# A change to a kernel

A Trainium2 kernel in raw Bass for eight cores. Each change is traced through the code before it is run; then its result is given, and at the end why.

## The inputs

From the reference program:

~~~python
kernel_name = 'mk_conv_preact_d2_conv_nhwc192_r2_f5de6b'
~~~

The reference program's inputs, by name, type and shape, before any split over the cores:

~~~text
x: float32 [16, 32, 32, 96]
L0_conv_Wq: float32 [96, 8, 32]
L0_conv_bq: float32 [8, 32]
L0_conv_Wk: float32 [98, 8, 32]
L0_conv_bk: float32 [8, 32]
L0_conv_Wv: float32 [98, 8, 32]
L0_conv_bv: float32 [8, 32]
L0_conv_Wo: float32 [8, 32, 96]
L0_conv_bo: float32 [96]
L1_conv_A: float32 [96, 96]
L1_conv_Bv: float32 [96]
L1_conv_Cv: float32 [96]
L1_conv_Dv: float32 [96]
L1_conv_res_scale: float32 [1]
~~~

## The kernel

This version passes the check below. Parts that the changes do not touch are left out, as marked.

~~~python
import concourse.bass as bass
from concourse import mybir
from contextlib import ExitStack
def after(eng, semaphore, count):
    if count > 0:
        eng.wait_ge(semaphore, count)
def scan_pieces(chunks, length, groups, ends_first):
    pieces, place, last = [], {}, length - 1
    def piece(name, powers, c0, c1, j, shift, src_j, *needs):
        place[name] = len(pieces)
        pieces.append((powers, c0, c1, j, shift, src_j, max([place[n] + 1 for n in needs], default=0)))
    def inside(c):
        return f"inside{next(n for n, (c0, c1) in enumerate(groups) if c0 <= c < c1)}.{last}"
    def end(c, powers):
        before = inside(0) if c == 1 else f"end{c - 1}"
        piece(f"end{c}", powers, c, c + 1, length - len(powers), 1, last, before, *([inside(c)] if inside(c) in place else []))
    for j in range(1, length):
        for n, (c0, c1) in enumerate(groups):
            if ends_first and (j, n) == (last, len(groups) - 1):
                end(1, [length])
            piece(f"inside{n}.{j}", [1], c0, c1, j, 0, j - 1, *([f"inside{n}.{j - 1}"] if j > 1 else []))
    for c in range(1, chunks):
# ... lines 23 to 31 left out
def pieces_through(pieces, chunk):
    return max(n for n, p in enumerate(pieces) if p[1] <= chunk < p[2]) + 1
def conv_attention_scan(nc, ins, out, shape, heads, depth, groups):
    B, H, W, C = shape
    f32 = mybir.dt.float32
    ALU, ACT, AX = mybir.AluOpType, mybir.ActivationFunctionType, mybir.AxisListType
    P = 128
    N_TOK = H * W
    HP, WP = H + 2, W + 2
    BR, BC = 4, 8
    KR, KC = BR + 2, BC + 2
    NB, NQ, NK, KPAD = W // BC, BR * BC, KR * KC, 64
    STRIPS = H // BR
    SLOTS = B * STRIPS
    HG = heads // 2
    QC = NB * NQ
    CA = C + 3
    NSEQ = H + W + 2
    CHUNK = 4
    CHUNKS = H // CHUNK
    HALF = H // 2
    MEMBERS = C // groups
    NJ = N_TOK // P
    K_ROWS = [[(0, 6), (6, 8), (14, 10), (24, 10)], [(0, 10), (10, 12), (22, 12)]]
    VALUE_BUFS = 3
    V_ROWS, V_PAIRS = [(0, 12), (12, 24), (24, HP)], NB // 2
    V_KEYS = KC * max(r1 - r0 for r0, r1 in V_ROWS)
    WIN_SLOTS = [-1, 0, 3, 7, 8, 10]
    V_SLOTS = [0, 1, 1, 2, 4, 5, 7, 8, 9, 10, 11, 12]
    EPS, SCALE = 1e-5, float(depth) ** -0.5
    PADS = 2
# ... lines 63 to 66 left out
    PLACES = ("early", "mid", "late", "end")
    JOBS = {(-1, n): job for n, job in enumerate([("XT", 0, 0), ("XT", 0, 1), ("G1", 0), ("K", 0, 0, 0), ("K", 0, 0, 1)])}
# ... lines 69 to 73 left out
    ORDER = sorted(JOBS, key=lambda at: (at[0], PLACES.index(at[1]) if at[0] >= 0 else at[1]))
    def drained_by_act(job):
        return job[0] == "XT" or (job[0] == "K" and job[3] == 0)
    def done_at(job):
        return [JOBS[at] for at in ORDER].index(job) + 1
    def drains_to(job):
        return sum(drained_by_act(JOBS[at]) == drained_by_act(job) for at in ORDER[:done_at(job)])
    ctx = ExitStack()
    with ctx:
        def sb(name, dims, dt=f32):
            return ctx.enter_context(nc.sbuf_tensor(name, dims, dt))
        def pb(name, banks=1):
            return ctx.enter_context(nc.psum_tensor(name, [P, 512 * banks], f32))
        def sem(name):
            return ctx.enter_context(nc.semaphore(name))
        fixed_in = sb("fixed_in", [P, P + KPAD])
        ident = fixed_in[:, 0:P]
# ... lines 91 to 105 left out
        POWER = {1: A1, 2: A2, 3: A3, 4: A4}
# ... lines 107 to 109 left out
        by_token = sb("by_token", [P, 2, NJ * C])
# ... lines 111 to 118 left out
        DS = depth + 1
# ... lines 120 to 127 left out
        x1 = sb("x1", [C, 2, N_TOK])
# ... lines 129 to 131 left out
        mean2 = gn2[:, :, 0:1]
        blank = sb("blank", [P, P])
        minus_half = sb("minus_half", [C, 1])
        s_bv = sb("s_bv", [C, 2, 1])
        b_bv = sb("b_bv", [C, 2, 1])
        s_dr = sb("s_dr", [C, 2, 1])
        state = sb("state", [C, 2, CHUNKS, CHUNK, NSEQ])
        gain = sb("gain", [C, 2, 2])
        direct = sb("direct", [C, 2, 2, H])
        weighed_lines = sb("weighed_lines", [C, 2, 2, H])
        c_diag = sb("c_diag", [C, C])
        own = sb("own", [C, 2, N_TOK])
# ... lines 144 to 147 left out
        pt_ps, op_ps, qt_ps, scan_ps, v_ps, job_ps = (pb(n) for n in ("pt_ps", "op_ps", "qt_ps", "scan_ps", "v_ps", "job_ps"))
        SCAN_BANKS = [[scan_ps], [v_ps, score_banks[0], qt_ps, score_banks[1]]]
        OUT_BANKS = [[job_ps, pt_ps], [op_ps, scan_ps]]
        LAST = SLOTS - 1
        def halves(s):
            return (0, 1) if s == LAST else (None,)
        def count(s, g):
            return s + 1 + (g or 0)
        def heads_of(g):
            return slice(0, heads) if g is None else slice(HG * g, HG * g + HG)
        def pairs_of(g):
            return range(HG) if g is None else range(HG // 2 * g, HG // 2 * (g + 1))
        def scores_of(g):
            banks = score_ps[:, :].rearrange("p (r h k) -> p r h k", r=2, k=KPAD)[:, :, 0:HG, 0:NK]
            return banks if g is None else banks[:, g:g + 1]
        def by_bank(ap, g):
            n = 2 if g is None else 1
            return ap.rearrange("p (r h) k -> p r h k", r=n)
        def pt_bank(g):
            return job_ps if g == 1 else pt_ps
        def o_bank(g):
            return op_ps if g is None else score_banks[g]
        def ot_bank(g):
            return qt_ps[:, 2 * QC:4 * QC] if g is None else pt_bank(g)
        def proj_bank(s):
            return v_ps[0:C, 0:QC] if s in (LAST - 2, LAST) else op_ps[0:C, 3 * QC:4 * QC]
        NORM_ROWS = [(0, 2 * BR + 1), (2 * BR + 1, H)]
        BANK_OF = {("XT", 0, 1): score_banks[0], ("K", 0, 0, 1): pt_ps, ("K", 0, 1, 1): scan_ps} | {("K", 1, part, 1): scan_ps for part in range(len(K_ROWS[1]))}
# ... lines 176 to 190 left out
        in_act = [sem("in_act0"), sem("in_act1")]
        scan_mm = [sem("scan_mm0"), sem("scan_mm1")]
        scan_add = [sem("scan_add0"), sem("scan_add1")]
        gain_ready = sem("gain_ready")
        own_ready = [sem("own_ready0"), sem("own_ready1")]
        down_weighed = [sem("down_weighed0"), sem("down_weighed1")]
        down_pool = [sem("down_pool0"), sem("down_pool1")]
        along_weighed, down_dve = sem("along_weighed"), sem("down_dve")
        dr2 = sem("dr2")
        line_terms = [sem("line_terms0"), sem("line_terms1")]
        lines_added = [sem("lines_added0"), sem("lines_added1")]
        last_lines, y_ready = sem("last_lines"), sem("y_ready")
        out_done, out_copied = sem("out_done"), sem("out_copied")
        tiles_done, tiles_copied = sem("tiles_done"), [sem("tiles_copied0"), sem("tiles_copied1")]
        stored = sem("stored")
        power_done, power_made = sem("power_done"), sem("power_made")
# ... lines 207 to 213 left out
        DRIFT_IN, SCAN_IN = 80, 32
# ... lines 215 to 217 left out
        def key_part(i, part, keys):
            r0, n = K_ROWS[i][part]
            return keys.rearrange("p (r w) -> p r w", w=WP)[:, r0:r0 + n, :]
        def key_bank(i, part, bank):
            n = K_ROWS[i][part][1]
            return bank[:, 0:n * WP].rearrange("p (r w) -> p r w", w=WP)
        def value_parts(s):
            i, n = divmod(s, STRIPS)
            parts = [(len(V_ROWS) * i + g, max(r0, BR * n), min(r1, BR * n + KR)) for g, (r0, r1) in enumerate(V_ROWS)]
            return [p for p in parts if p[1] < p[2]]
        def loads_of(s):
            return 16 * sum(2 * len(value_parts(n)) for n in range(s % VALUE_BUFS, s + 1, VALUE_BUFS))
        def groups_at(slot):
            return [g for g in range(len(WIN_SLOTS)) if WIN_SLOTS[g] == slot]
        def pairs_at(slot):
            return [m for m in range(len(V_SLOTS)) if V_SLOTS[m] == slot]
        def drained(job):
            return act_drained if drained_by_act(job) else dve_drained
        def by_head(scores):
            return scores.rearrange("p (h k) -> p h k", k=KPAD)
        def pair_at(j):
            return 2 * (j % 2) + j // 2
        def columns(i, t0, t1):
            return state[:, i].rearrange("c a j n -> c (a j) n")[:, t0:t1, 0:W]
        def rows(i, t0, t1):
            return state[:, i].rearrange("c a j n -> c (a j) n")[:, t0:t1, W:W + H]
        def diagonal(i, k):
            return state[:, i].rearrange("c a j n -> c (a j) n")[:, :, W + H + k]
        DOWN_CHUNKS = [[(0, 4), (4, 8)], [(0, 2), (2, 4), (4, 6)]]
        LAST_CHUNKS = (6, 8)
        LINE_CHUNKS = [(0, 3), (3, 6), (6, 8)]
        TILES = N_TOK // P
        def diagonals(i):
            return state[:, i].rearrange("c a j n -> c n (a j)")[:, W + H:W + H + 2]
        LINES = [slice(0, (W + 1) * (H - 1) + 1, W + 1), slice(W - 1, (W - 1) * H + 1, W - 1)]
        SCAN_GROUPS = [(0, 2), (2, 5), (5, 8)]
        PIECES = [scan_pieces(CHUNKS, CHUNK, [(0, 4), (4, 8)], False), scan_pieces(CHUNKS, CHUNK, SCAN_GROUPS, True)]
        SCAN_FROM = SLOTS - 4
        SCAN_AT = [(SCAN_FROM, 4)] + [(SLOTS - 3, k) for k in range(1, 4)] + [(SLOTS - 2, k) for k in range(4)] + [(LAST, 2)]
        TAIL_PIECES = range(len(SCAN_AT), len(PIECES[0]))
        NORM2_SLOT = STRIPS + 2
        def pieces_at(s, k):
            return [SCAN_AT.index((s, k))] if (s, k) in SCAN_AT else []
        def scan_bank(i, p):
            powers_, c0, c1 = PIECES[i][p][:3]
            bank, n = SCAN_BANKS[i][p % len(SCAN_BANKS[i])], (c1 - c0) * len(powers_)
            return bank[0:C, 0:n * NSEQ].rearrange("c (a j n) -> c a j n", j=len(powers_), n=NSEQ)
        ROUNDS = [[(T1, None, A1)], [(A2, T1, A1), (T2, A1, T1)], [(A3, T1, A2), (A4, T2, A2)]]
        POWER_SLOT = 3
        block = ctx.enter_context(nc.Block())
        def line_part(k, c0, c1):
            first, step = LINES[k].start, LINES[k].step
            return slice(first + step * CHUNK * c0, first + step * (CHUNK * c1 - 1) + 1, step)
        def chunk_rows(c0, c1):
            return slice(W * CHUNK * c0, W * CHUNK * c1)
        def down(i, c0, c1):
            return columns(i, CHUNK * c0, CHUNK * c1)
        def along(i, c0, c1):
            return rows(i, CHUNK * c0, CHUNK * c1).rearrange("c w h -> c h w")
        def by_rows(ap):
            return ap.rearrange("c (h q j) -> c h q j", q=W // NJ, j=NJ)
        def y_half(u):
            n = NJ // 2
            return y_cm[:, :].rearrange("c j (h q) -> c h q j", q=W // NJ)[:, :, :, n * u:n * u + n]
        def half_of(ap, u):
            n = NJ // 2
            return by_rows(ap)[:, :, :, n * u:n * u + n]
        @block.sync
        def _(sp):
            sp.dma_start(ident, ins["constants"][:, 0:P]).then_inc(norm_in, 16)
            half = slice(NJ // 2 * C, NJ * C)
            sp.dma_start(by_token[:, 0, half], x_v[0][:, half]).then_inc(x_halves[1], 16)
            sp.dma_start(weights[:, :, :].rearrange("c k n -> c (k n)"), ins["weights"]).then_inc(weights_in, 16)
            sp.dma_start(xp[C:CA, 0, :], ins["pos_k"]).then_inc(pos_in[0], 16)
            for r in range(2):
                sp.dma_start(wv_rows[:, P * r:P * r + P].rearrange("c (g n) -> c g n", g=2), ins["rows"][:, 0:heads * depth].rearrange("c (g r n) -> c r g n", g=2, r=2)[:, r])\
                    .then_inc(drift_in, 16)
            sp.dma_start(pos, ins["rows"][:, heads * depth:]).then_inc(drift_in, 16)
            for hg in range(2):
                sp.dma_start(wo[2 * depth * hg:2 * depth * (hg + 1)], ins["wo"].rearrange("(r n) (g c) -> n g r c", r=2, g=2)[:, hg]).then_inc(drift_in, 16)
            sp.dma_start(fixed_in[:, P:], ins["constants"][:, P:]).then_inc(mask_in, 16)
            sp.dma_start(vecs[:, :], ins["vectors"]).then_inc(scan_in, 16)
            sp.dma_start(powers[:, A1, :], ins["A"]).then_inc(scan_in, 16)
            sp.dma_start(by_token[:, 1, :], x_v[1]).then_inc(x_loaded, 16)
            sp.dma_start(xp[C:CA, 1, :], ins["pos_k"]).then_inc(pos_in[1], 16)
            def load_values(s):
                after(sp, pv_done, s - VALUE_BUFS + 1)
                for g, r0, r1 in value_parts(s):
                    sp.wait_ge(v_ready, V_PAIRS * (g + 1))
                    n, first = divmod(s, STRIPS)[1], V_ROWS[g % len(V_ROWS)][0]
                    dst, src = KC * (r0 - BR * n), KC * (r0 - first)
                    for e in range(2):
                        sp.dma_start(v_sb[KPAD * e + dst:KPAD * e + dst + KC * (r1 - r0), s % VALUE_BUFS, :, e].rearrange("k b j d -> k b (j d)"),
                                     v_tok[src:src + KC * (r1 - r0), g % 2, :, e].rearrange("k b j d -> k b (j d)")).then_inc(v_loaded[s % VALUE_BUFS], 16)
            sp.wait_ge(values_zeroed, 1)
            sp.wait_ge(ones_made, 1)
            for s in range(SLOTS):
                load_values(s)
            for u in range(2):
                sp.wait_ge(out_copied, u + 1)
                half = slice(NJ // 2 * C * u, NJ // 2 * C * (u + 1))
                sp.dma_start(y_v[0][:, half], by_token[:, 0, half]).then_inc(stored, 16)
            for u in range(2):
                sp.wait_ge(tiles_copied[u], 1)
                n = TILES // 2
                sp.dma_start(y_t[1][:, n * u:n * u + n, :], by_token[:, 1, n * C * u:n * C * (u + 1)].rearrange("p (t c) -> p t c", c=C)).then_inc(stored, 16)
            sp.wait_ge(stored, 16 * 4)
        @block.tensor
        def _(pe):
# ... lines 327 to 342 left out
            def queries(s):
                i, n = divmod(s, STRIPS)
                after(pe, ot_ready, s - 3)
                pe.wait_ge(xp_ready, 2 * i + (1 if n < 2 else 2))
                src = xp_img[i][:, 1 + BR * n:1 + BR * n + BR, 1:W + 1].rearrange("p r (b c) -> p r b c", c=BC)
                for hg in range(2):
                    dst = qt_ps[:, QC * hg:QC * hg + QC].rearrange("p (b r c) -> p r b c", b=NB, c=BC)
                    done = nc.tensor.matmul(dst, wq[:, P * hg:P * hg + P], src, start=True, stop=True)
                done.then_inc(q_done, 1)
# ... lines 352 to 362 left out
            def transposes(s, g=None):
                pe.wait_ge(exped, count(s, g))
                after(pe, pt_ready, s)
                if g == 1:
                    pe.wait_ge(drained(JOBS[ORDER[-1]]), drains_to(JOBS[ORDER[-1]]))
                for j in pairs_of(g):
                    src = probs[:, s % 2, 2 * j:2 * j + 2, :].rearrange("p h k -> p (h k)")
                    done = nc.tensor.transpose(pt_bank(g)[:, P * j:P * j + P], src, ident)
                done.then_inc(transposed, 1)
# ... lines 372 to 384 left out
            def turn(s, g=None):
                pe.wait_ge(o_ready, count(s, g))
                if g is None:
                    after(pe, ot_ready, s)
                    pe.wait_ge(q_ready, min(s + 4, SLOTS))
                for half in range(2) if g is None else [g]:
                    done = nc.tensor.transpose(ot_bank(g)[:, QC * half:QC * half + QC], o_sb[:, s % 2, P * half:P * half + P], ident)
                done.then_inc(turned, 1)
# ... lines 393 to 406 left out
            def group_statistics(bank, stats):
                stats = stats[:, :, :].rearrange("c k n -> c (k n)")
                n = stats.shape[1]
                for m in range(MEMBERS):
                    done = nc.tensor.matmul(bank[0:C, n * m:n * m + n], members[:, m, :], stats, start=True, stop=True)
                return done
# ... lines 413 to 457 left out
            def scan_product(i, p):
                nb = len(SCAN_BANKS[i])
                terms, c0, c1, _, shift, src_j, needs = PIECES[i][p]
                if p == 0:
                    pe.wait_ge(power_made, len(ROUNDS))
                    pe.wait_ge(in_pool[i], 2 - i)
                if i == 0 and p < 2:
                    pe.wait_ge(in_dve[0], p + 1)
                    pe.wait_ge(in_act[0], p + 1)
                if i == 1 and p < 3:
                    pe.wait_ge(in_dve[1], p + 2)
                    pe.wait_ge(in_act[1], p + 1)
                after(pe, scan_add[i], max(needs, p - nb + 1))
                for j, power in enumerate(terms):
                    done = nc.tensor.matmul(scan_bank(i, p)[:, :, j, :], powers[:, POWER[power], :], state[:, i, c0 - shift:c1 - shift, src_j, :],
                                            start=True, stop=True)
                done.then_inc(scan_mm[i], 1)
            def out_transposes(u):
                pe.wait_ge(y_ready, u + 1)
                for j in range(NJ // 2):
                    done = nc.tensor.transpose(OUT_BANKS[0][u][:, C * j:C * j + C], y_cm[:, u * (NJ // 2) + j, :], ident[0:C, 0:C])
                done.then_inc(out_done, 1)
            def tile(t):
                return OUT_BANKS[1][2 * t // TILES][:, C * (t % (TILES // 2)):C * (t % (TILES // 2) + 1)]
            def open_tiles(u):
                nc.tensor.matmul(tile(TILES // 2 * u), blank[:, :], blank[:, 0:C], start=True, stop=False)
            def out_own(t0, t1):
                group = next(n for n, (c0, c1) in enumerate(LINE_CHUNKS) if t1 <= c1)
                pe.wait_ge(lines_added[1], 2 + 2 * min(group + 1, len(LINE_CHUNKS) - 1))
                pe.wait_ge(down_pool[1], next((n + 1 for n, (_, c1) in enumerate(DOWN_CHUNKS[1]) if t1 <= c1), len(DOWN_CHUNKS[1])))
                if t1 == TILES:
                    pe.wait_ge(last_lines, 2)
                for t in range(t0, t1):
                    done = nc.tensor.matmul(tile(t), own[:, 1, P * t:P * t + P], ident[0:C, 0:C], start=False, stop=t % (TILES // 2) == TILES // 2 - 1)
                if t1 % (TILES // 2) == 0:
                    done.then_inc(tiles_done, 1)
            def out_rows(u):
                pe.wait_ge(scan_add[1], len(PIECES[1]))
                for h in range(H // 2 * u, H // 2 * (u + 1)):
                    part = slice(W * (h % CHUNK), W * (h % CHUNK) + W)
                    nc.tensor.matmul(tile(h // CHUNK)[part], rows(1, 0, W)[:, :, h], c_diag[:, :], start=False, stop=False)
            def keep_busy(n, bank):
                for _ in range(n):
                    nc.tensor.matmul(bank[:, 0:P], blank[:, :], blank[:, :], start=True, stop=True)
# ... lines 502 to 586 left out
            scan_product(0, next(rest))
            keep_busy(4, job_ps)
            scan_product(0, next(rest))
            keep_busy(2, job_ps)
            pe.wait_ge(dr_made, 1)
            for p in range(len(PIECES[1])):
                scan_product(1, p)
                if p == 17:
                    out_transposes(0)
            pe.wait_ge(averaged2, 1)
            open_tiles(0)
            pe.wait_ge(scan_add[0], len(PIECES[0]))
            open_tiles(1)
            out_transposes(1)
            out_own(0, 3)
            out_rows(0)
            out_own(3, 4)
            out_rows(1)
            out_own(4, 6)
            out_own(6, TILES)
        @block.scalar
        def _(act):
            def windows(g):
                i, part = divmod(g, len(V_ROWS))
                r0, r1 = V_ROWS[part]
                act.wait_ge(xp_ready, 2 * i + 2)
                after(act, v_done, V_PAIRS * (g - 1))
                first = xp_img[i][:, r0:r1, 0:KC]
                src = bass.AP(tensor=first.tensor, offset=first.offset, ap=[first.ap[0], [BC, NB], [WP, r1 - r0], [1, KC]])
                nc.scalar.activation(xw[:, g % 2, :, 0:KC * (r1 - r0)].rearrange("p b (r w) -> p b r w", w=KC), src, ACT.Copy).then_inc(win_ready, 1)
            def exps(s, g=None):
                act.wait_ge(shifted, count(s, g))
                pr = probs[:, s % 2, heads_of(g), 0:NK]
                nc.scalar.activation(pr, pr, ACT.Exp, scale=SCALE).then_inc(exped, 1)
            def q_copy(s):
                after(act, scored, s - 1)
                act.wait_ge(q_done, s + 1)
                nc.scalar.activation(q_sb[:, s % 2].rearrange("p g q -> p (g q)"), qt_ps[:, 0:2 * QC], ACT.Copy).then_inc(q_ready, 1)
            def v_copy(m):
                g, pair = divmod(m, V_PAIRS)
                n = KC * (V_ROWS[g % len(V_ROWS)][1] - V_ROWS[g % len(V_ROWS)][0])
                readers = [s for s in range(SLOTS) if g - 2 in [part[0] for part in value_parts(s)]]
                for s in readers[-VALUE_BUFS:]:
                    act.wait_ge(v_loaded[s % VALUE_BUFS], loads_of(s))
                act.wait_ge(v_done, m + 1)
                nc.scalar.activation(v_tok[0:n, g % 2, 2 * pair:2 * pair + 2].rearrange("k b e j d -> k (b e j) d")[:, :, 0:depth],
                                     v_ps[0:n, :].rearrange("k (h d) -> k h d", d=depth), ACT.Copy)\
                    .then_inc(v_ready, 1)
            def pt_copy(s, g=None):
                after(act, pv_done, s - 1)
                act.wait_ge(transposed, count(s, g))
                j0, j1 = pairs_of(g)[0], pairs_of(g)[-1] + 1
                nc.scalar.activation(pt_sb[:, s % 2, j0:j1].rearrange("p j b q -> p (j b q)"), pt_bank(g)[:, P * j0:P * j1], ACT.Copy)\
                    .then_inc(pt_ready, 1)
            def ot_copy(s, g=None):
                after(act, projected, s - 1)
                act.wait_ge(turned, count(s, g))
                h0, h1 = (0, 2) if g is None else (g, g + 1)
                nc.scalar.activation(ot_sb[:, s % 2, h0:h1].rearrange("p g q -> p (g q)"), ot_bank(g)[:, QC * h0:QC * h1], ACT.Copy).then_inc(ot_ready, 1)
# ... lines 646 to 658 left out
            def job_slot(s, where):
                job = JOBS.get((s, where), ("none",))
                if job[0] not in ("XT", "K") or not drained_by_act(job):
                    return
                if job == ("XT", 1, 0):
                    act.wait_ge(xp_ready, 2)
                    act.wait_ge(res_ready, 1)
                drain_job(job)
            def scan_inputs(i, t0, t1):
                act.wait_ge(scale2, i + 1)
                tokens = x1[:, i, :].rearrange("c (h w) -> c h w", w=W)
                nc.scalar.activation(rows(i, t0, t1).rearrange("c w h -> c h w"), tokens[:, :, t0:t1], ACT.Identity, bias=b_bv[:, i, :], scale=s_bv[:, i, :])\
                    .then_inc(in_act[i], 1)
            def own_part(i):
                act.wait_ge(gain_ready, 2 * (i + 1))
                nc.scalar.activation(own[:, i, :], x1[:, i, :], ACT.Identity, bias=gain[:, i, 1:2], scale=gain[:, i, 0:1]).then_inc(own_ready[i], 1)
            def weigh_down(i, c0, c1):
                act.wait_ge(scan_add[i], pieces_through(PIECES[i], c1 - 1))
                after(act, down_pool[0], i * len(DOWN_CHUNKS[0]))
                dst = weighed[:, 0, chunk_rows(c0, c1)].rearrange("c (h w) -> c h w", w=W)
                nc.scalar.activation(dst, down(i, c0, c1), ACT.Copy, scale=cvec).then_inc(down_weighed[i], 1)
            def weigh_along(c0, c1):
                act.wait_ge(scan_add[0], pieces_through(PIECES[0], c1 - 1))
                dst = weighed[:, 1, :].rearrange("c (h w) -> c w h", w=W)[:, CHUNK * c0:CHUNK * c1, :]
                nc.scalar.activation(dst, rows(0, CHUNK * c0, CHUNK * c1), ACT.Copy, scale=cvec).then_inc(along_weighed, 1)
            def weigh_lines(i, c0, c1):
                act.wait_ge(scan_add[i], pieces_through(PIECES[i], c1 - 1))
                part = slice(CHUNK * c0, CHUNK * c1)
                nc.scalar.activation(weighed_lines[:, i, :, part], diagonals(i)[:, :, part], ACT.Copy, scale=cvec).then_inc(line_terms[i], 1)
            def out_copy(u):
                act.wait_ge(out_done, u + 1)
                n = NJ // 2 * C
                nc.scalar.activation(by_token[:, 0, u * n:u * n + n], OUT_BANKS[0][u][:, 0:n], ACT.Copy).then_inc(out_copied, 1)
            def tiles_copy():
                act.wait_ge(tiles_done, 2)
                n = TILES // 2 * C
                nc.scalar.activation(by_token[:, 1, n:2 * n], OUT_BANKS[1][1][:, 0:n], ACT.Copy).then_inc(tiles_copied[1], 1)
            half = slice(0, NJ // 2 * C)
            act.dma_start(by_token[:, 0, half], x_v[0][:, half]).then_inc(x_halves[0], 16)
            act.wait_ge(stats1_done, 1)
            drain_job(("XT", 0, 0))
# ... lines 700 to 705 left out
            act.wait_ge(drift_done, 2)
            nc.scalar.activation(drift[:, :], scan_ps[0:2, 0:C], ACT.Copy, scale=-1.0).then_inc(drift_made, 1)
            act.wait_ge(pos_in[0], 16)
            act.wait_ge(borders_zeroed, 1)
# ... lines 710 to 755 left out
            weigh_lines(0, 0, CHUNKS)
            own_part(1)
            weigh_along(*DOWN_CHUNKS[0][1])
            weigh_down(1, *DOWN_CHUNKS[1][0])
            weigh_lines(1, *LINE_CHUNKS[0])
            weigh_down(1, *DOWN_CHUNKS[1][1])
            out_copy(0)
            weigh_down(1, *DOWN_CHUNKS[1][2])
            weigh_lines(1, *LINE_CHUNKS[1])
            out_copy(1)
            tiles_copy()
        @block.vector
        def _(dve):
            def add_mask(s, g=None):
                after(dve, transposed, s - 1)
                dve.wait_ge(scored, s + 1)
                nc.vector.tensor_tensor(by_bank(probs[:, s % 2, heads_of(g), 0:NK], g), scores_of(g), by_bank(mask[:, heads_of(g)], g), ALU.add)\
                    .then_inc(masked, 1)
            def maxima(s, g=None):
                dve.wait_ge(masked, count(s, g))
                after(dve, shifted, s - 1)
                nc.vector.tensor_reduce(mx[:, s % 2, heads_of(g)], probs[:, s % 2, heads_of(g), 0:NK], AX.X, ALU.max).then_inc(maxed, 1)
            def normalize_heads(s, g=None):
                order = "p (h d) -> p h d"
                by_heads = o_bank(g)[:, 0:heads * DS].rearrange(order, d=DS)[:, heads_of(g)]
                dve.wait_ge(pv_done, count(s, g))
                nc.vector.reciprocal(rsum[:, s % 2, heads_of(g)].unsqueeze(2), by_heads[:, :, depth:DS]).then_inc(recipd, 1)
                after(dve, turned, s - 1)
                dve.wait_ge(recipd, count(s, g))
                o_heads = by_heads[:, :, 0:depth]
                nc.vector.tensor_tensor(o_sb[:, s % 2, :].rearrange(order, d=depth)[:, heads_of(g)], o_heads,
                                        rsum[:, s % 2, heads_of(g)].unsqueeze(2).broadcast_to(list(o_heads.shape)), ALU.mult).then_inc(o_ready, 1)
            def add_residual(s):
                i, n = divmod(s, STRIPS)
                if n == 0:
                    dve.wait_ge(res_ready, i + 1)
                dve.wait_ge(projected, s + 1)
                part = slice(BR * W * n, BR * W * (n + 1))
                order = "c (r b k) -> c b r k"
                nc.vector.tensor_tensor(x1[:, i, part].rearrange(order, b=NB, k=BC),
                                        proj_bank(s).rearrange("c (b r k) -> c b r k", b=NB, k=BC),
                                        x_res[:, i, part].rearrange(order, b=NB, k=BC), ALU.add).then_inc(x1_ready, 1)
            def moments2(i, k):
                n = N_TOK // STATS2
                dve.wait_ge(x1_ready, STRIPS * i + (k + 1) * STRIPS // STATS2)
                nc.vector.bn_stats(stats2[:, i, k, :], x1[:, i, n * k:n * k + n]).then_inc(stats2_done, 1)
            def group_moments(gn, bank, parts, averaged, made):
                nc.vector.bn_aggr(gn[:, 0:2], bank[0:C, 0:MEMBERS * parts * 6]).then_inc(averaged[0], 1)
                dve.wait_ge(*averaged)
                nc.vector.tensor_scalar(gn[:, 2:3], gn[:, 1:2], EPS, None, ALU.add).then_inc(made, 1)
            def normalize(i, part):
                r0, r1 = NORM_ROWS[part]
                dve.wait_ge(rstd1, i + 1)
                nc.vector.tensor_scalar(xp_img[i][0:C, 1 + r0:1 + r1, 1:W + 1], x_cm[:, W * r0:W * r1].rearrange("c (h w) -> c h w", w=W),
                                        gn1[:, 0:1], gn1[:, 3:4], ALU.subtract, ALU.mult).then_inc(xp_ready, 1)
            def drain_keys(job):
                _, i, part, hg = job
                bank = BANK_OF.get(job, job_ps)
                dve.wait_ge(job_done, done_at(job))
                r0, n = K_ROWS[i][part]
                dst = k_bd[:, i, hg, :, WP * r0:WP * (r0 + n)]
                nc.vector.tensor_tensor(dst, bank[:, 0:WP * n].unsqueeze(1).broadcast_to([P, 2, WP * n]),
                                        parity[:, :].unsqueeze(2).broadcast_to([P, 2, WP * n]), ALU.mult).then_inc(dve_drained, 1)
            def job_slot(s, where):
                job = JOBS.get((s, where), ("none",))
                if job[0] == "K" and not drained_by_act(job):
                    drain_keys(job)
                elif job[0] in ("G1", "G2"):
                    dve.wait_ge(job_done, done_at(job))
                    gn, parts, made = (gn1, 2, guarded1) if job[0] == "G1" else (gn2[:, job[1], :], STATS2, guarded2)
                    group_moments(gn, job_ps, parts, (dve_drained, drains_to(job)), made)
            def scales(i):
                gn = gn2[:, i, :]
                dve.wait_ge(dr_made, 1)
                dve.wait_ge(rstd2, i + 1)
                nc.vector.tensor_tensor(s_bv[:, i, :], gn[:, 3:4], bvec, ALU.mult)
                nc.vector.scalar_tensor_tensor(b_bv[:, i, :], gn[:, 3:4], minus_b, mean2[:, i, :], ALU.mult, ALU.mult).then_inc(scale2, 1)
            def scan_inputs(i, t0, t1):
                dve.wait_ge(scale2, i + 1)
                tokens = x1[:, i, :].rearrange("c (h w) -> c h w", w=W)
                nc.vector.tensor_scalar(columns(i, t0, t1), tokens[:, t0:t1], mean2[:, i, :], s_bv[:, i, :], ALU.subtract, ALU.mult)\
                    .then_inc(in_dve[i], 1)
            def scan_sum(i, p):
                dve.wait_ge(scan_mm[i], p + 1)
                terms, c0, c1, j = PIECES[i][p][:4]
                dst = state[:, i, c0:c1, j:j + len(terms), :]
                nc.vector.tensor_tensor(dst, dst, scan_bank(i, p), ALU.add).then_inc(scan_add[i], 1)
            def add_down(c0, c1):
                dve.wait_ge(scan_add[1], len(PIECES[1]))
                dve.wait_ge(lines_added[1], 2)
                part = own[:, 1, chunk_rows(c0, c1)].rearrange("c (h w) -> c h w", w=W)
                nc.vector.scalar_tensor_tensor(part, down(1, c0, c1), cvec, part, ALU.mult, ALU.add).then_inc(down_dve, 1)
            def add_lines(c0, c1):
                dve.wait_ge(down_dve, 1)
                for k in range(2):
                    part = own[:, 1, line_part(k, c0, c1)]
                    nc.vector.scalar_tensor_tensor(part, diagonal(1, k)[:, CHUNK * c0:CHUNK * c1], cvec, part, ALU.mult, ALU.add).then_inc(last_lines, 1)
            def tiles_copy():
                dve.wait_ge(tiles_done, 1)
                n = TILES // 2 * C
                nc.vector.tensor_copy(by_token[:, 1, 0:n], OUT_BANKS[1][0][:, 0:n]).then_inc(tiles_copied[0], 1)
            def power_copy(r):
                dve.wait_ge(power_done, r + 1)
                first, n = ROUNDS[r][0][0], len(ROUNDS[r])
                assert [x[0] for x in ROUNDS[r]] == list(range(first, first + n))
                nc.vector.tensor_copy(powers[:, first:first + n, :].rearrange("c k n -> c (k n)"), scan_ps[0:C, 0:C * n]).then_inc(power_made, 1)
            nc.vector.memset(blank[:, :], 0.0).then_inc(blank_zeroed, 1)
            dve.wait_ge(norm_in, 16)
            nc.vector.tensor_reduce(parity[:, :], ident.rearrange("p (a e d) -> p e a d", e=2, d=depth), AX.XY, ALU.add).then_inc(parity_made, 1)
            of_group = ident[0:C, 0:C].rearrange("p (g m) -> p m g", m=MEMBERS).unsqueeze(3)
            nc.vector.tensor_copy(members[:, :, :].rearrange("p m (g k) -> p m g k", k=MEMBERS),
                                  of_group.broadcast_to([C, MEMBERS, groups, MEMBERS])).then_inc(members_made, 1)
            for u, bank in enumerate((job_ps, score_banks[0])):
                dve.wait_ge(job_done, u + 1)
                nc.vector.bn_stats(stats1[:, u, :], bank[0:C, :]).then_inc(stats1_done, 1)
            dve.wait_ge(act_drained, drains_to(("XT", 0, 1)))
            dve.wait_ge(job_done, done_at(("G1", 0)))
# ... lines 873 to 950 left out
                    scan_sum(0, next(rest))
            for p in range(len(PIECES[1])):
                scan_sum(1, p)
            add_down(*LAST_CHUNKS)
            add_lines(*LINE_CHUNKS[-1])
            tiles_copy()
        @block.gpsimd
        def _(pool):
            def shift(s, g=None):
                pool.wait_ge(maxed, count(s, g))
                scores = probs[:, s % 2, heads_of(g), 0:NK]
                nc.gpsimd.tensor_tensor(scores, scores, mx[:, s % 2, heads_of(g)].unsqueeze(2).broadcast_to(list(scores.shape)), ALU.subtract)\
                    .then_inc(shifted, 1)
            def inverse_root(gn, made):
                nc.gpsimd.tensor_tensor(gn[:, 3:4], gn[:, 2:3], minus_half[:, :], ALU.pow).then_inc(made, 1)
            def add_down(i, n):
                part = chunk_rows(*DOWN_CHUNKS[i][n])
                pool.wait_ge(own_ready[i], 1)
                pool.wait_ge(down_weighed[i], n + 1)
                nc.gpsimd.tensor_tensor(own[:, i, part], own[:, i, part], weighed[:, 0, part], ALU.add).then_inc(down_pool[i], 1)
            def scan_inputs(i):
                pool.wait_ge(scale2, i + 1)
                for k, line in enumerate(LINES[:2 - i]):
                    nc.gpsimd.tensor_scalar(diagonal(i, k), x1[:, i, line], mean2[:, i, :], s_bv[:, i, :], ALU.subtract, ALU.mult)\
                        .then_inc(in_pool[i], 1)
            def drift_scale(i):
                pool.wait_ge(rstd2, i + 1)
                pool.wait_ge(dr_made, 1)
                nc.gpsimd.tensor_tensor(s_dr[:, i, :], gn2[:, i, 3:4], drvec, ALU.mult).then_inc(dr2, 1)
            def gains(i):
                pool.wait_ge(dr2, i + 1)
                nc.gpsimd.tensor_scalar(gain[:, i, 0:1], s_dr[:, i, :], 2.0, 1.0, ALU.mult, ALU.add).then_inc(gain_ready, 1)
                nc.gpsimd.tensor_scalar(gain[:, i, 1:2], s_dr[:, i, :], -2.0, mean2[:, i, :], ALU.mult, ALU.mult).then_inc(gain_ready, 1)
            def own_lines(i):
                pool.wait_ge(dr2, i + 1)
                for k, line in enumerate(LINES):
                    nc.gpsimd.tensor_scalar(direct[:, i, k, :], x1[:, i, line], mean2[:, i, :], s_dr[:, i, :], ALU.subtract, ALU.mult)\
                        .then_inc(line_terms[i], 1)
            def add_lines(i, source, c0, c1):
                for k in range(2):
                    part = own[:, i, line_part(k, c0, c1)]
                    nc.gpsimd.tensor_tensor(part, part, source[:, k, CHUNK * c0:CHUNK * c1], ALU.add).then_inc(lines_added[i], 1)
            def finish(u):
                pool.wait_ge(along_weighed, len(DOWN_CHUNKS[0]))
                pool.wait_ge(lines_added[0], 4)
                nc.gpsimd.tensor_tensor(y_half(u), half_of(weighed[:, 1, :], u), half_of(own[:, 0, :], u), ALU.add).then_inc(y_ready, 1)
            def residual(i):
                if i == 1:
                    pool.wait_ge(act_drained, drains_to(("XT", 1, 1)))
                nc.gpsimd.tensor_tensor(x_res[:, i, :], x_cm[:, :], fixed[:, :], ALU.add).then_inc(res_ready, 1)
            nc.gpsimd.memset(minus_half[:, :], -0.5).then_inc(pads_zeroed, 1)
            nc.gpsimd.memset(probs[:, :, :, :], 0.0).then_inc(pads_zeroed, 1)
            nc.gpsimd.memset(xp[0:C, 0, :], 0.0).then_inc(borders_zeroed, 1)
            pool.wait_ge(pads_zeroed, PADS)
            pool.wait_ge(guarded1, 1)
# ... lines 1006 to 1012 left out
            nc.gpsimd.tensor_tensor(fixed[:, :].rearrange("c (h w) -> c h w", w=W), of_columns.broadcast_to([C, H, W]),
                                    of_rows.broadcast_to([C, H, W]), ALU.add).then_inc(fixed_made, 1)
            pool.wait_ge(fixed_made, 1)
            for s in range(1, SLOTS):
# ... lines 1017 to 1025 left out
                if s == LAST:
                    pool.wait_ge(own_ready[0], 1)
                    pool.wait_ge(line_terms[0], 2)
                    add_lines(0, direct[:, 0], 0, CHUNKS)
                if s == NORM2_SLOT + 1:
                    pool.wait_ge(guarded2, 1)
                    inverse_root(gn2[:, 0, :], rstd2)
                    scan_inputs(0)
                    drift_scale(0)
                if s == SCAN_FROM:
                    own_lines(0)
                    gains(0)
            pool.wait_ge(lines_added[0], 2)
            add_down(0, 0)
            pool.wait_ge(guarded2, 2)
            inverse_root(gn2[:, 1, :], rstd2)
            scan_inputs(1)
            drift_scale(1)
            gains(1)
            own_lines(1)
            add_down(0, 1)
            pool.wait_ge(down_pool[0], len(DOWN_CHUNKS[0]))
            pool.wait_ge(line_terms[0], 3)
            add_lines(0, weighed_lines[:, 0], 0, CHUNKS)
            pool.wait_ge(own_ready[1], 1)
            pool.wait_ge(line_terms[1], 2)
            add_lines(1, direct[:, 1], 0, CHUNKS)
            finish(0)
            pool.wait_ge(lines_added[1], 2)
            add_down(1, 0)
            finish(1)
            add_down(1, 1)
            pool.wait_ge(down_pool[1], 2)
            pool.wait_ge(line_terms[1], 3)
            add_lines(1, weighed_lines[:, 1], *LINE_CHUNKS[0])
            add_down(1, 2)
            pool.wait_ge(down_pool[1], 3)
            pool.wait_ge(lines_added[1], 4)
            pool.wait_ge(line_terms[1], 4)
            add_lines(1, weighed_lines[:, 1], *LINE_CHUNKS[1])
CORES, GROUPS = 8, 32
def shape_constants(h, w):
    import numpy as _np
    br, bc, pad = 4, 8, 64
    kr, kc = br + 2, bc + 2
    r, q, a, b = _np.meshgrid(_np.arange(br), _np.arange(bc), _np.arange(kr), _np.arange(kc), indexing="ij")
    near = (a >= r) & (a <= r + 2) & (b >= q) & (b <= q + 2)
    mask = _np.full((br * bc, pad), -1e30)
    mask[:, :kr * kc] = _np.where(near.reshape(br * bc, kr * kc), 0, -1e30)
    rows, cols = _np.meshgrid(_np.arange(-1, h + 1) - (h - 1) / 2, _np.arange(-1, w + 1) - (w - 1) / 2, indexing="ij")
    pos_k = _np.stack([cols, rows, _np.ones_like(rows)])
    pos_q = _np.zeros((2, w + h))
    pos_q[0, :w], pos_q[1, w:] = cols[0, 1:-1], rows[1:-1, 0]
    constants = _np.concatenate([_np.eye(128), _np.tile(mask, (w // bc, 1))], axis=1)
    f = lambda v: _np.ascontiguousarray(v, dtype=_np.float32)
    return {"pos_k": f(pos_k.reshape(3, -1)), "pos_q": f(pos_q), "constants": f(constants)}
def kernel(**inputs):
# ... lines 1083 to 1092 left out
    def rows_of(name, blank):
        weights = given["L0_conv_W" + name].reshape(-1, hd)
        return _np.concatenate([weights, _np.zeros((blank, hd), weights.dtype), given["L0_conv_b" + name].reshape(1, hd)], axis=0)
# ... lines 1096 to 1107 left out
    args = {n.removeprefix("in_"): nc.dram_tensor(n, a.shape, _mybir.dt.from_np(a.dtype), kind="ExternalInput").ap() for n, a in shards[0].items()}
    out = nc.dram_tensor("out_0", (per, h, w, c), _mybir.dt.float32, kind="ExternalOutput").ap()
# ... lines 1110 to 1113 left out
~~~

## The check

Each version is built for the chip and then run in the instruction-level simulator with its race detector on. The run must end, and the outputs must be finite and agree with the reference within bounds. A version can fail by a data race, a semaphore race, a deadlock, NaN or inf, wrong values, a read of memory that it has not written, or a refusal by the build. The simulator fills memory that was never written with NaN and refuses most reads of bytes that still belong to an earlier tile. The race detector takes semaphore waits and drains, with what follows from them, as order. Queue order serves between TensorE's matmuls and transposes, except in the row-tile case below; on another engine it does not order a compute instruction's write after an earlier compute instruction's read, whatever the distance. It also counts as data races, when nothing orders them, two engines on one PSUM bank and 32-partition quadrant, reads included; two matmuls from different row tiles of one tiling mode into one bank and quadrant; and two Pool instructions in which different Q7 cores both read or both write the same 16 partitions, the cores being counted from each operand's start partition. A wait on an engine's compute instruction covers its earlier compute instructions. Most reads of SBUF or PSUM bytes last written under another tensor's name are refused, padding included.

## Change 1, to the kernel above

~~~diff
--- before.py
+++ after.py
@@ -136,8 +136,8 @@
         b_bv = sb("b_bv", [C, 2, 1])
         s_dr = sb("s_dr", [C, 2, 1])
         state = sb("state", [C, 2, CHUNKS, CHUNK, NSEQ])
-        gain = sb("gain", [C, 2, 2])
-        direct = sb("direct", [C, 2, 2, H])
+        gain = sb("gain", [C, 2, 4])
+        direct = sb("direct", [C, 2, H])
         weighed_lines = sb("weighed_lines", [C, 2, 2, H])
         c_diag = sb("c_diag", [C, C])
         own = sb("own", [C, 2, N_TOK])
@@ -191,7 +191,7 @@
         in_act = [sem("in_act0"), sem("in_act1")]
         scan_mm = [sem("scan_mm0"), sem("scan_mm1")]
         scan_add = [sem("scan_add0"), sem("scan_add1")]
-        gain_ready = sem("gain_ready")
+        gain_ready, line_gain_ready = sem("gain_ready"), sem("line_gain_ready")
         own_ready = [sem("own_ready0"), sem("own_ready1")]
         down_weighed = [sem("down_weighed0"), sem("down_weighed1")]
         down_pool = [sem("down_pool0"), sem("down_pool1")]
@@ -245,7 +245,7 @@
             return state[:, i].rearrange("c a j n -> c (a j) n")[:, :, W + H + k]
         DOWN_CHUNKS = [[(0, 4), (4, 8)], [(0, 2), (2, 4), (4, 6)]]
         LAST_CHUNKS = (6, 8)
-        LINE_CHUNKS = [(0, 3), (3, 6), (6, 8)]
+        LINE_CHUNKS = [(0, 4), (4, 6), (6, 8)]
         TILES = N_TOK // P
         def diagonals(i):
             return state[:, i].rearrange("c a j n -> c n (a j)")[:, W + H:W + H + 2]
@@ -479,23 +479,20 @@
                 done.then_inc(out_done, 1)
             def tile(t):
                 return OUT_BANKS[1][2 * t // TILES][:, C * (t % (TILES // 2)):C * (t % (TILES // 2) + 1)]
-            def open_tiles(u):
-                nc.tensor.matmul(tile(TILES // 2 * u), blank[:, :], blank[:, 0:C], start=True, stop=False)
             def out_own(t0, t1):
                 group = next(n for n, (c0, c1) in enumerate(LINE_CHUNKS) if t1 <= c1)
-                pe.wait_ge(lines_added[1], 2 + 2 * min(group + 1, len(LINE_CHUNKS) - 1))
+                pe.wait_ge(lines_added[1], 2 * min(group + 1, len(LINE_CHUNKS) - 1))
                 pe.wait_ge(down_pool[1], next((n + 1 for n, (_, c1) in enumerate(DOWN_CHUNKS[1]) if t1 <= c1), len(DOWN_CHUNKS[1])))
                 if t1 == TILES:
                     pe.wait_ge(last_lines, 2)
                 for t in range(t0, t1):
-                    done = nc.tensor.matmul(tile(t), own[:, 1, P * t:P * t + P], ident[0:C, 0:C], start=False, stop=t % (TILES // 2) == TILES // 2 - 1)
-                if t1 % (TILES // 2) == 0:
-                    done.then_inc(tiles_done, 1)
+                    nc.tensor.matmul(tile(t), own[:, 1, P * t:P * t + P], ident[0:C, 0:C], start=t % (TILES // 2) == 0, stop=False, is_transpose=True)
             def out_rows(u):
                 pe.wait_ge(scan_add[1], len(PIECES[1]))
                 for h in range(H // 2 * u, H // 2 * (u + 1)):
                     part = slice(W * (h % CHUNK), W * (h % CHUNK) + W)
-                    nc.tensor.matmul(tile(h // CHUNK)[part], rows(1, 0, W)[:, :, h], c_diag[:, :], start=False, stop=False)
+                    done = nc.tensor.matmul(tile(h // CHUNK)[part], rows(1, 0, W)[:, :, h], c_diag[:, :], start=False, stop=h >= H // 2 * (u + 1) - CHUNK)
+                done.then_inc(tiles_done, 1)
             def keep_busy(n, bank):
                 for _ in range(n):
                     nc.tensor.matmul(bank[:, 0:P], blank[:, :], blank[:, :], start=True, stop=True)
@@ -587,23 +584,20 @@
             scan_product(0, next(rest))
             keep_busy(4, job_ps)
             scan_product(0, next(rest))
-            keep_busy(2, job_ps)
+            keep_busy(1, job_ps)
             pe.wait_ge(dr_made, 1)
             for p in range(len(PIECES[1])):
                 scan_product(1, p)
-                if p == 17:
+                if p == len(PIECES[1]) - 3:
                     out_transposes(0)
             pe.wait_ge(averaged2, 1)
-            open_tiles(0)
+            out_own(*LINE_CHUNKS[0])
+            out_rows(0)
             pe.wait_ge(scan_add[0], len(PIECES[0]))
-            open_tiles(1)
+            out_own(*LINE_CHUNKS[1])
+            out_own(*LINE_CHUNKS[2])
+            out_rows(1)
             out_transposes(1)
-            out_own(0, 3)
-            out_rows(0)
-            out_own(3, 4)
-            out_rows(1)
-            out_own(4, 6)
-            out_own(6, TILES)
         @block.scalar
         def _(act):
             def windows(g):
@@ -669,6 +663,11 @@
                 tokens = x1[:, i, :].rearrange("c (h w) -> c h w", w=W)
                 nc.scalar.activation(rows(i, t0, t1).rearrange("c w h -> c h w"), tokens[:, :, t0:t1], ACT.Identity, bias=b_bv[:, i, :], scale=s_bv[:, i, :])\
                     .then_inc(in_act[i], 1)
+            def own_lines():
+                act.wait_ge(line_gain_ready, 2)
+                act.wait_ge(own_ready[1], 1)
+                for line in LINES:
+                    nc.scalar.activation(own[:, 1, line], x1[:, 1, line], ACT.Identity, bias=gain[:, 1, 3:4], scale=gain[:, 1, 2:3]).then_inc(own_ready[1], 1)
             def own_part(i):
                 act.wait_ge(gain_ready, 2 * (i + 1))
                 nc.scalar.activation(own[:, i, :], x1[:, i, :], ACT.Identity, bias=gain[:, i, 1:2], scale=gain[:, i, 0:1]).then_inc(own_ready[i], 1)
@@ -756,13 +755,13 @@
             weigh_lines(0, 0, CHUNKS)
             own_part(1)
             weigh_along(*DOWN_CHUNKS[0][1])
+            own_lines()
             weigh_down(1, *DOWN_CHUNKS[1][0])
             weigh_lines(1, *LINE_CHUNKS[0])
             weigh_down(1, *DOWN_CHUNKS[1][1])
-            out_copy(0)
             weigh_down(1, *DOWN_CHUNKS[1][2])
             weigh_lines(1, *LINE_CHUNKS[1])
-            out_copy(1)
+            out_copy(0)
             tiles_copy()
         @block.vector
         def _(dve):
@@ -842,7 +841,7 @@
                 nc.vector.tensor_tensor(dst, dst, scan_bank(i, p), ALU.add).then_inc(scan_add[i], 1)
             def add_down(c0, c1):
                 dve.wait_ge(scan_add[1], len(PIECES[1]))
-                dve.wait_ge(lines_added[1], 2)
+                dve.wait_ge(own_ready[1], 3)
                 part = own[:, 1, chunk_rows(c0, c1)].rearrange("c (h w) -> c h w", w=W)
                 nc.vector.scalar_tensor_tensor(part, down(1, c0, c1), cvec, part, ALU.mult, ALU.add).then_inc(down_dve, 1)
             def add_lines(c0, c1):
@@ -854,6 +853,14 @@
                 dve.wait_ge(tiles_done, 1)
                 n = TILES // 2 * C
                 nc.vector.tensor_copy(by_token[:, 1, 0:n], OUT_BANKS[1][0][:, 0:n]).then_inc(tiles_copied[0], 1)
+            def out_copy(u):
+                dve.wait_ge(out_done, u + 1)
+                n = NJ // 2 * C
+                nc.vector.tensor_copy(by_token[:, 0, u * n:u * n + n], OUT_BANKS[0][u][:, 0:n]).then_inc(out_copied, 1)
+            def line_gains():
+                dve.wait_ge(dr2, 2)
+                nc.vector.tensor_scalar(gain[:, 1, 2:3], s_dr[:, 1, :], 3.0, 1.0, ALU.mult, ALU.add).then_inc(line_gain_ready, 1)
+                nc.vector.scalar_tensor_tensor(gain[:, 1, 3:4], s_dr[:, 1, :], -3.0, mean2[:, 1, :], ALU.mult, ALU.mult).then_inc(line_gain_ready, 1)
             def power_copy(r):
                 dve.wait_ge(power_done, r + 1)
                 first, n = ROUNDS[r][0][0], len(ROUNDS[r])
@@ -951,9 +958,12 @@
                     scan_sum(0, next(rest))
             for p in range(len(PIECES[1])):
                 scan_sum(1, p)
+                if p == 1:
+                    line_gains()
             add_down(*LAST_CHUNKS)
             add_lines(*LINE_CHUNKS[-1])
             tiles_copy()
+            out_copy(1)
         @block.gpsimd
         def _(pool):
             def shift(s, g=None):
@@ -965,7 +975,7 @@
                 nc.gpsimd.tensor_tensor(gn[:, 3:4], gn[:, 2:3], minus_half[:, :], ALU.pow).then_inc(made, 1)
             def add_down(i, n):
                 part = chunk_rows(*DOWN_CHUNKS[i][n])
-                pool.wait_ge(own_ready[i], 1)
+                pool.wait_ge(own_ready[i], 1 if i == 0 else 3)
                 pool.wait_ge(down_weighed[i], n + 1)
                 nc.gpsimd.tensor_tensor(own[:, i, part], own[:, i, part], weighed[:, 0, part], ALU.add).then_inc(down_pool[i], 1)
             def scan_inputs(i):
@@ -981,11 +991,10 @@
                 pool.wait_ge(dr2, i + 1)
                 nc.gpsimd.tensor_scalar(gain[:, i, 0:1], s_dr[:, i, :], 2.0, 1.0, ALU.mult, ALU.add).then_inc(gain_ready, 1)
                 nc.gpsimd.tensor_scalar(gain[:, i, 1:2], s_dr[:, i, :], -2.0, mean2[:, i, :], ALU.mult, ALU.mult).then_inc(gain_ready, 1)
-            def own_lines(i):
-                pool.wait_ge(dr2, i + 1)
+            def own_lines():
+                pool.wait_ge(dr2, 1)
                 for k, line in enumerate(LINES):
-                    nc.gpsimd.tensor_scalar(direct[:, i, k, :], x1[:, i, line], mean2[:, i, :], s_dr[:, i, :], ALU.subtract, ALU.mult)\
-                        .then_inc(line_terms[i], 1)
+                    nc.gpsimd.tensor_scalar(direct[:, k, :], x1[:, 0, line], mean2[:, 0, :], s_dr[:, 0, :], ALU.subtract, ALU.mult).then_inc(line_terms[0], 1)
             def add_lines(i, source, c0, c1):
                 for k in range(2):
                     part = own[:, i, line_part(k, c0, c1)]
@@ -1026,14 +1035,14 @@
                 if s == LAST:
                     pool.wait_ge(own_ready[0], 1)
                     pool.wait_ge(line_terms[0], 2)
-                    add_lines(0, direct[:, 0], 0, CHUNKS)
+                    add_lines(0, direct, 0, CHUNKS)
                 if s == NORM2_SLOT + 1:
                     pool.wait_ge(guarded2, 1)
                     inverse_root(gn2[:, 0, :], rstd2)
                     scan_inputs(0)
                     drift_scale(0)
                 if s == SCAN_FROM:
-                    own_lines(0)
+                    own_lines()
                     gains(0)
             pool.wait_ge(lines_added[0], 2)
             add_down(0, 0)
@@ -1042,27 +1051,21 @@
             scan_inputs(1)
             drift_scale(1)
             gains(1)
-            own_lines(1)
             add_down(0, 1)
             pool.wait_ge(down_pool[0], len(DOWN_CHUNKS[0]))
             pool.wait_ge(line_terms[0], 3)
             add_lines(0, weighed_lines[:, 0], 0, CHUNKS)
-            pool.wait_ge(own_ready[1], 1)
-            pool.wait_ge(line_terms[1], 2)
-            add_lines(1, direct[:, 1], 0, CHUNKS)
             finish(0)
-            pool.wait_ge(lines_added[1], 2)
             add_down(1, 0)
-            finish(1)
             add_down(1, 1)
             pool.wait_ge(down_pool[1], 2)
-            pool.wait_ge(line_terms[1], 3)
+            pool.wait_ge(line_terms[1], 1)
             add_lines(1, weighed_lines[:, 1], *LINE_CHUNKS[0])
             add_down(1, 2)
             pool.wait_ge(down_pool[1], 3)
-            pool.wait_ge(lines_added[1], 4)
-            pool.wait_ge(line_terms[1], 4)
+            pool.wait_ge(line_terms[1], 2)
             add_lines(1, weighed_lines[:, 1], *LINE_CHUNKS[1])
+            finish(1)
 CORES, GROUPS = 8, 32
 def shape_constants(h, w):
     import numpy as _np
~~~

### Trace

1. The hunks in order.
   - `gain` becomes [C,2,4]. `direct` becomes [C,2,H].
   - New semaphore `line_gain_ready`.
   - `LINE_CHUNKS` becomes (0,4),(4,6),(6,8).
   - PE: `open_tiles` goes. `out_own` uses `is_transpose=True`, with start at `t % 4 == 0`. `lines_added[1]` thresholds drop by 2. `tiles_done` moves to `out_rows`.
   - PE tail: one less `keep_busy`, `out_transposes(0)` at `len(PIECES[1]) - 3`, own before rows per half, `out_transposes(1)` last.
   - Scalar: new `own_lines` writes `own[:, 1, line]` and increments `own_ready[1]`. `out_copy(0)` moves and `out_copy(1)` leaves.
   - Vector: `add_down` waits `own_ready[1]` 3. New `out_copy` and `line_gains`. `out_copy(1)` comes after `tiles_copy`.
   - Pool: `own_lines` serves image 0 only, `add_lines(1, direct...)` goes, waits are renumbered, `finish(1)` goes last.

2. Sizes. CHUNK 4 and `W` 32 (tile t equals chunk t, 128 tokens) give TILES 8. `gain` grows by 16 bytes per partition and `direct` shrinks, so space is no concern.

3. Are the line values right? Before, a line token held x(1+2s) − 2sm, plus s(x−m) from `direct`. Now gain columns 2 and 3 hold 3s+1 and −3s·m, so x(1+3s) − 3sm is the same value. `LINES[0]` is 0, 33, ..., 1023 and `LINES[1]` is 31, 62, ..., 992. With even width they share no token, so overwriting loses nothing.

4. Are the new gain reads ordered? `line_gains` waits `dr2` 2, which covers `drift_scale(1)` and, through `rstd2` and `guarded2`, the mean. Both SBUF inputs of the `scalar_tensor_tensor` start at partition 0. Pool writes columns 0 and 1 and Vector writes 2 and 3, so bytes are disjoint. Scalar waits `line_gain_ready` 2 and `own_ready[1]` 1, which orders its line writes after `own_part(1)`. Closed.

5. Can `line_gains` deadlock? It stands after `scan_sum(1, 1)`. `scan_product(1, 0)` already needs `in_pool[1]` 1, and pool issues `drift_scale(1)` straight after `scan_inputs(1)`, with waits met by earlier Vector work. Scalar reaches `own_lines()` after all its scan inputs, as the printed tail holds none. No cycle.

6. `own_ready[1]` runs 1, 2, 3, all from Scalar. Pool `add_down(1, n)` and Vector `add_down(6, 8)` wait 3. Vector touches rows 24 to 31 only; pool's down and line chunks end at row 23. Closed.

7. Pool lines. `line_terms[1]` now has Scalar increments only: 1 after (0,4), 2 after (4,6), and pool waits match. Before the first group pool waits `down_pool[1]` 2, covering rows 0 to 15. Before the second it waits 3, covering rows 16 to 23. `out_own(0, 4)` waits `lines_added[1]` 2 and `down_pool[1]` 2. `out_own(4, 6)` waits 4 and 3. `out_own(6, 8)` adds `last_lines` 2, which follows `down_dve`. All sources of `own` are covered.

8. PSUM accumulation. t=0 has start=True on 128 partitions, so the bank's written-bits clear in all four quadrants. Tiles 1 to 3 with start=False overwrite where bits are clear. The Trainium skill's PSUM page reports that an fp32 transpose sets its bits, while only 1- or 2-byte transposes never accumulate. The later `out_rows` matmuls therefore add. In half 1, t=4 opens `scan_ps` after `scan_add[0]` reaches its full count; t=5 to 7 follow. Operands are fp32 with an fp32 output, [C,128] against a C by C identity, the same orientation as `out_transposes`. Closed.

9. `tiles_done`: `out_rows(0)` gives 1 after rows 0 to 15, and `out_rows(1)` gives 2. TensorE completes matmuls in order, so the last row's increment covers its bank. Vector copies `op_ps` at 1 and Scalar copies `scan_ps` at 2; these are separate banks. `out_transposes(1)` writes `pt_ps`, a third.

10. `out_transposes(0)` waits `y_ready` 1. `finish(0)` needs `along_weighed` 2 and `lines_added[0]` 4, none of which needs a late piece of scan 1. `finish(1)` comes at the end and PE asks for `y_ready` 2 only in its last call. No cycle.

11. Does `out_copied` still mean what the sync queue reads into it? Scalar's `out_copy(0)` waits `out_done` 1, writes `by_token[:, 0, 0:4C]` from `job_ps` and increments `out_copied`. Vector's `out_copy(1)` waits `out_done` 2, writes the other half from `pt_ps` and increments the same `out_copied`. The sync queue does `sp.wait_ge(out_copied, u + 1)`: at value 1 it stores half 0.

12. Before, both increments came from Scalar, so value 1 could only be u=0. Is there now a chain from Scalar's `out_copy(0)` to Vector's `out_copy(1)`? Vector waits `tiles_done` 1 and `out_done` 2. PE's route to `out_done` 2 waits `y_ready` 2, `scan_add[0]`, `scan_add[1]`, `lines_added[1]` 4, `down_pool[1]` 3 and `last_lines` 2. Pool's last inputs from Scalar are `down_weighed[1]` 3 and `line_terms[1]` 2. Both are raised before `out_copy(0)` in Scalar's program. Nothing waits on `out_copy(0)` except the sync queue. The overview in the Trainium skill states that engines run in parallel and order only through semaphores, so no edge exists.

13. Consequence: the first increment can be Vector's. The wait for 1 can be met by either increment, and the half 0 store may then read `by_token` while Scalar has not written it. Even if Scalar is usually earlier in time, the order is not established. `tiles_copied` is split into two semaphores for its two engines; `out_copied` is one. The wait for 2 is sound.

14. Ranking. The ambiguous wait in step 11 exists on every schedule, as a fault in the ordering itself. The unordered access to `by_token` half 0 is its consequence. Values would probably be right in a typical run. The forecast is a semaphore race on `out_copied`, with a data race report as the nearest alternative.

Verdict before the run: it fails with a semaphore race (chance of passing: 6 in 100).

### Result

The version failed with a semaphore race.

~~~text
SemaphoreRace: DVE (I-2196) increments semaphore 163:out_copied from 1 to 2 and is not ordered after SP (I-142)'s wait for it >= 1, which can be met by Activation (I-1793) (incremented it to 1) and also by this update: on hardware the wait may pass after either.
~~~

## Trying a fix

Step 13 found it: SP (I-142)'s wait for `out_copied` >= 1 can be met by Activation (I-1793), `out_copy(0)`, or by DVE (I-2196), `out_copy(1)`. Each half needs its own semaphore, as `tiles_copied` has, keeping the change's split of the copies between engines.

~~~diff
--- before.py
+++ after.py
@@ -201,5 +201,5 @@
         lines_added = [sem("lines_added0"), sem("lines_added1")]
         last_lines, y_ready = sem("last_lines"), sem("y_ready")
-        out_done, out_copied = sem("out_done"), sem("out_copied")
+        out_done, out_copied = sem("out_done"), [sem("out_copied0"), sem("out_copied1")]
         tiles_done, tiles_copied = sem("tiles_done"), [sem("tiles_copied0"), sem("tiles_copied1")]
         stored = sem("stored")
@@ -315,5 +315,5 @@
                 load_values(s)
             for u in range(2):
-                sp.wait_ge(out_copied, u + 1)
+                sp.wait_ge(out_copied[u], 1)
                 half = slice(NJ // 2 * C * u, NJ // 2 * C * (u + 1))
                 sp.dma_start(y_v[0][:, half], by_token[:, 0, half]).then_inc(stored, 16)
@@ -688,5 +688,5 @@
                 act.wait_ge(out_done, u + 1)
                 n = NJ // 2 * C
-                nc.scalar.activation(by_token[:, 0, u * n:u * n + n], OUT_BANKS[0][u][:, 0:n], ACT.Copy).then_inc(out_copied, 1)
+                nc.scalar.activation(by_token[:, 0, u * n:u * n + n], OUT_BANKS[0][u][:, 0:n], ACT.Copy).then_inc(out_copied[u], 1)
             def tiles_copy():
                 act.wait_ge(tiles_done, 2)
@@ -857,5 +857,5 @@
                 dve.wait_ge(out_done, u + 1)
                 n = NJ // 2 * C
-                nc.vector.tensor_copy(by_token[:, 0, u * n:u * n + n], OUT_BANKS[0][u][:, 0:n]).then_inc(out_copied, 1)
+                nc.vector.tensor_copy(by_token[:, 0, u * n:u * n + n], OUT_BANKS[0][u][:, 0:n]).then_inc(out_copied[u], 1)
             def line_gains():
                 dve.wait_ge(dr2, 2)
~~~

Each store now waits for a semaphore with exactly one increment, raised by the copy that wrote its half, so no other engine can satisfy the wait. The patch adds one semaphore, and no wait cycle. The remaining risk is a fault that the race hid, such as wrong values from the transposes that open the accumulation or from the new line gains. Both looked sound in the trace, so the run should pass. Chance of passing: 90 in 100.

The patched version passed the check.

The run confirms the patched version under the check; it was not run on a chip. The patch cures the fault: each store waits for the one copy that writes its half. It adds no order beyond that and keeps the change whole, with Scalar and Vector still sharing the copies, at the price of one more semaphore. The hunks were run only together, so none is proven alone.

## Why change 1 failed

A wait for at least a count names a producer only if no other increment can meet it first. An increment that the wait did not count is safe when it is ordered after the wait, or after the increments that the wait counted. The message states the first part, and the Trainium skill's overview adds that engines run in parallel and are ordered only by semaphores.

In the passing kernel both copies were Scalar instructions in program order on a strict FIFO engine, so count 1 meant half 0.

On a chip, a Vector increment landing first would let the store of half 0 read `by_token` before Scalar's copy is written. That is real harm, not run.

The trace in hindsight. Steps 11 to 13 decided it, and they hold: the search for a chain from Scalar's `out_copy(0)` to Vector's `out_copy(1)` finds none. The patched version's pass settles, for the checker, the doubts in steps 4 to 10: line gains, line overwrites, transposes opening the accumulation, and the moved waits. It settles none of them for a chip. Step 5 assumed that Scalar's scan inputs all stand before the printed tail, and those lines are left out. It also credits Vector with the waits of `drift_scale(1)`: the wait for `rstd2` 2 is met by Pool's own `inverse_root`, and the line that raises `dr_made` is left out.

To carry over. When one of two producers that each add 1 to the same semaphore moves to another engine, check every wait below the full count: it identifies a producer only if the later increment is ordered after the earlier one or after that wait, or if each producer has its own semaphore.
